# A change to a kernel

A Trainium2 kernel in raw Bass. Each change is traced through the code before it is run; then its result is given, and at the end why.

## The inputs

From the reference program:

~~~python
kernel_name = 'mk_gnn_ffn_d4_gnn_r32_c1dbd3'
~~~

The reference program's inputs, by name, type and shape:

~~~text
x: float32 [3125, 256]
src: int32 [50000]
dst: int32 [50000]
edge_type_6: int32 [50000]
edge_type_64: int32 [50000]
L0_gnn_query_emb: float32 [256]
L0_gnn_Wq: float32 [256, 256]
L0_gnn_bq: float32 [256]
L0_gnn_Wk: float32 [256, 256]
L0_gnn_bk: float32 [256]
L0_gnn_Wv: float32 [256, 256]
L0_gnn_bv: float32 [256]
L0_gnn_rel_w: float32 [64, 64]
L0_gnn_Wo: float32 [256, 256]
L0_gnn_bo: float32 [256]
L0_gnn_gamma: float32 [256]
L0_gnn_beta: float32 [256]
L0_ffn_router_w: float32 [8, 256]
L0_ffn_w1: float32 [8, 256, 256]
L0_ffn_b1: float32 [8, 256]
L0_ffn_w2: float32 [8, 256, 256]
L0_ffn_b2: float32 [8, 256]
L1_gnn_W: float32 [6, 256, 256]
L1_gnn_b: float32 [6, 256]
L1_gnn_in_proj_w: float32 [768, 256]
L1_gnn_in_proj_b: float32 [768]
L1_gnn_attn_out_w: float32 [256, 256]
L1_gnn_attn_out_b: float32 [256]
L1_gnn_proj_w: float32 [256, 256]
L1_gnn_proj_b: float32 [256]
L1_ffn_Wr: float32 [256, 8]
L1_ffn_br: float32 [8]
L1_ffn_ln_g: float32 [8, 256]
L1_ffn_ln_b: float32 [8, 256]
L1_ffn_W1: float32 [8, 256, 1024]
L1_ffn_b1: float32 [8, 1024]
L1_ffn_W2: float32 [8, 1024, 256]
L1_ffn_b2: float32 [8, 256]
L2_gnn_W: float32 [256, 256]
L2_gnn_b: float32 [256]
L2_ffn_Wr: float32 [256, 8]
L2_ffn_br: float32 [8]
L2_ffn_W1: float32 [8, 256, 256]
L2_ffn_b1: float32 [8, 256]
L2_ffn_g1: float32 [8, 256]
L2_ffn_be1: float32 [8, 256]
L2_ffn_m1: float32 [8, 256]
L2_ffn_v1: float32 [8, 256]
L2_ffn_W2: float32 [8, 256, 256]
L2_ffn_b2: float32 [8, 256]
L2_ffn_g2: float32 [8, 256]
L2_ffn_be2: float32 [8, 256]
L2_ffn_m2: float32 [8, 256]
L2_ffn_v2: float32 [8, 256]
L2_ffn_Wo: float32 [8, 256, 256]
L2_ffn_bo: float32 [8, 256]
L3_gnn_W: float32 [256, 256]
L3_gnn_b: float32 [256]
L3_ffn_sW1: float32 [256, 256]
L3_ffn_sb1: float32 [256]
L3_ffn_sW2: float32 [256, 128]
L3_ffn_sb2: float32 [128]
L3_ffn_sW3: float32 [128, 256]
L3_ffn_sb3: float32 [256]
L3_ffn_eW1: float32 [4, 256, 128]
L3_ffn_eb1: float32 [4, 128]
L3_ffn_eW2: float32 [4, 128, 64]
L3_ffn_eb2: float32 [4, 64]
L3_ffn_eW3: float32 [4, 64, 256]
L3_ffn_eb3: float32 [4, 256]
L3_ffn_gW: float32 [256, 4]
L3_ffn_gb: float32 [4]
~~~

## The kernel

This version passes the check below. Parts that the changes do not touch are left out, as marked.

~~~python
from contextlib import ExitStack
import numpy as np
import concourse.bass as bass
from concourse import mybir
F32 = mybir.dt.float32
I32 = mybir.dt.int32
U32 = mybir.dt.uint32
BF16 = mybir.dt.bfloat16
ALU = mybir.AluOpType
ACT = mybir.ActivationFunctionType
AX = mybir.AxisListType
ds = bass.ds
N = 3125
D = 256
K2 = D // 128
P = 125
T = N // P
G = 5
GT = T // G
# ... lines 20 to 31 left out
WR = R6 * WN
VB = 4
FAR = 1000000
class Env:
    def __init__(self, nc, a, out):
        self.nc, self.a, self.out, self.phase = nc, a, out, 0
    def row(self, name):
        return self.a[name].rearrange("(o d) -> o d", o=1)
def round_up(a, b):
    return -(-a // b) * b
VT = round_up(REAL + T - 1, VB)
# ... lines 43 to 48 left out
def tiles_of_batch(engine, tile_of_visit, k, tiles):
    return [engine.value_load(tile_of_visit[0:1, ds(k * VB + i, 1)], min_val=0, max_val=tiles - 1) for i in range(VB)]
RING = 8
# ... lines 52 to 61 left out
        self.env, self.batches = env, batches
        self.rows = env.ring
# ... lines 64 to 85 left out
        self.env = env
# ... lines 87 to 92 left out
    def sem(self):
        s = self.set[self.used]
        self.used += 1
        return s
# ... lines 97 to 101 left out
def sb(env, stack, name, shape, dt=F32):
    return stack.enter_context(env.nc.sbuf_tensor(f"{name}_{env.phase}", shape, dt))
def ps(env, stack, name, shape, dt=F32):
# ... lines 105 to 115 left out
def setup_phase(env, a):
    nc = env.nc
    ph = Phase(env)
    with ExitStack() as st:
# ... lines 120 to 148 left out
        with nc.Block() as block:
# ... lines 150 to 178 left out
            def _(v):
# ... lines 180 to 212 left out
                for j, (n, width, count, visits, out) in enumerate(passes):
                    for s, (w0, m) in enumerate(sets[j]):
                        at = key_col[j] + s
# ... lines 216 to 224 left out
                for j, (n, width, count, visits, out) in enumerate(passes):
# ... lines 226 to 231 left out
                    tiles = env.tile_of_visit if out is None else out.tile
# ... lines 233 to 264 left out
            def _(pe):
                pe.wait_ge(masked, 3)
                for j, (n, width, count, visits, out) in enumerate(passes):
                    for s, (w0, m) in enumerate(sets[j]):
                        at = key_col[j] + s
# ... lines 270 to 304 left out
def stats_phase(env, x, mean=None, rstd=None):
    nc = env.nc
    mean, rstd = mean or env.mean, rstd or env.rstd
    ph = Phase(env)
    with ExitStack() as st:
# ... lines 310 to 314 left out
        with nc.Block() as block:
# ... lines 316 to 333 left out
            def _(act):
                act.wait_ge(whole, 2)
                act.activation(std[:], mv[:, :, 1:2].rearrange("p t o -> p (t o)"), ACT.Sqrt,
                               bias=eps[:]).then_inc(rooted, 1)
def qkv_phase(env):
    nc = env.nc
    ph = Phase(env)
    a = env.a
    with ExitStack() as st:
        w_sb = sb(env, st, "w_sb", [128, K2, 3 * D])
        bias_bc = sb(env, st, "bias_bc", [P, 3 * D])
# ... lines 345 to 348 left out
        x_t = sb(env, st, "x_t", [128, T, K2 * P])
# ... lines 350 to 354 left out
        present, prepared, w_landed, bias_landed, query_landed, query_scaled = [ph.sem() for _ in range(6)]
        normed_made, turned, turned_out, kv_multiplied, kv_made, q_multiplied, q_made = [ph.sem() for _ in range(7)]
        kv_stored = [ph.sem() for _ in range(2)]
        with nc.Block() as block:
# ... lines 359 to 378 left out
            def _(v):
# ... lines 380 to 386 left out
                def keys_values(g):
                    if g >= 2:
                        v.wait_ge(kv_stored[g % 2], 16 * (g // 2))
                    for t in group(g):
                        v.wait_ge(kv_multiplied, t + 1)
                        v.tensor_tensor(kv_rows[:, t % (2 * GT), :], kv_ps[0:P, t % 2, :], bias_bc[:, D:3 * D], ALU.add).then_inc(kv_made, 1)
# ... lines 393 to 407 left out
                for t in range(T):
                    v.wait_ge(q_multiplied, t + 1)
                    v.tensor_tensor(env.q[:, t, :], q_ps[0:P, t % 2, 0:D], bias_bc[:, 0:D], ALU.add).then_inc(q_made, 1)
# ... lines 411 to 439 left out
            def _(act):
                act.wait_ge(prepared, 1)
                act.wait_ge(query_scaled, 1)
                moments.root(act, 0, eps[:])
                for g in range(G):
                    if g + 1 < G:
                        moments.root(act, g + 1, eps[:])
                    for t in group(g):
                        act.wait_ge(turned, t + 1)
                        for k in range(K2):
                            ins = act.activation(x_t[:, t, k * P:(k + 1) * P], turned_ps[:, t % 2, k * P:(k + 1) * P], ACT.Identity,
                                                 bias=query_s[:, k:k + 1])
                        ins.then_inc(turned_out, 1)
def project_phase(env, w, bias, cols, kind, out_table=None):
    nc = env.nc
    ph = Phase(env)
    banks = -(-cols // 512)
    with ExitStack() as st:
        w_sb = sb(env, st, "w_sb", [128, K2, cols])
        bias_bc = sb(env, st, "bias_bc", [P, cols])
        normed = sb(env, st, "normed", [P, GT, D])
        x_t = sb(env, st, "x_t", [128, GT, K2, P])
        rows = sb(env, st, "rows", [P, GT, cols])
# ... lines 463 to 468 left out
        added, rows_ready, stored = ph.sem(), ph.sem(), ph.sem()
        loads = 1 + (bias is not None) + (kind == "qkv")
        stores = 2 if kind == "qkv" else 1
        with nc.Block() as block:
            @block.sync
            def _(sp):
                ph.clear_other()
                sp.dma_start(w_sb[:], w).then_inc(w_landed, 16)
                if bias is not None:
                    sp.dma_start(bias_bc[:], bias).then_inc(w_landed, 16)
# ... lines 479 to 481 left out
                with sp.Fori(0, G) as g:
                    for i in range(GT):
                        sp.wait_ge(rows_ready, g * GT + i + 1)
# ... lines 485 to 492 left out
            def _(v):
# ... lines 494 to 497 left out
                with v.Fori(0, G) as g:
# ... lines 499 to 505 left out
                    for i in range(GT):
                        t = g * GT + i
                        v.wait_ge(multiplied, t + 1 + GT)
                        for b in range(banks):
                            s = slice(b * 512, min(cols, b * 512 + 512))
                            here = prod[0:P, i % 2, b, 0:s.stop - s.start]
# ... lines 512 to 517 left out
                        if kind == "qkv":
                            v.tensor_copy(env.q[:, ds(t, 1), :].rearrange("p o d -> p (o d)"),
                                          rows[:, i, 0:D]).then_inc(rows_ready, 1)
                        elif kind == "scaled":
                            v.tensor_scalar(rows[:, i, :], rows[:, i, :], env.scale[:, ds(t, 1)], None,
                                            ALU.mult).then_inc(rows_ready, 1)
                        else:
                            v.sem_inc(rows_ready, 1)
# ... lines 526 to 570 left out
def score_phase(env):
    nc = env.nc
    ph = Phase(env)
    batches = VT // VB
    with ExitStack() as st:
# ... lines 576 to 590 left out
        with nc.Block() as block:
# ... lines 592 to 600 left out
            def _(v):
# ... lines 602 to 610 left out
                def one_batch(k, slot, lap):
# ... lines 612 to 617 left out
                    v.tensor_tensor(terms[:].rearrange("p v (h d) -> p v h d", h=HEADS), k_rows,
                                    rel.unsqueeze(2).to_broadcast([128, VB, HEADS, HD]), ALU.add).then_inc(gather.freed, 1)
# ... lines 620 to 672 left out
def weights_phase(env):
    nc = env.nc
    ph = Phase(env)
    rows = HEADS * RUNS
    length = SPAN * 128
    groups = [(i, min(4, SPAN - i)) for i in range(0, SPAN, 4)]
    with ExitStack() as st:
# ... lines 680 to 700 left out
        with nc.Block() as block:
# ... lines 702 to 730 left out
            def _(act):
# ... lines 732 to 735 left out
                for g, (lo, n) in enumerate(groups):
                    s = slice(lo * 128, (lo + n) * 128)
                    act.wait_ge(lowered, g + 1)
                    act.activation(score[:, s], ahead[:, s], ACT.Exp, scale=HD ** -0.5).then_inc(weighed, 1)
            @block.vector
            def _(v):
# ... lines 742 to 746 left out
                v.tensor_copy(key_runs[:], env.rel_dst[:, 0:VT].rearrange("p (r i) -> p i r", i=SPAN).unsqueeze(2).to_broadcast(
# ... lines 748 to 794 left out
def attend_phase(env):
    nc = env.nc
    ph = Phase(env)
    batches = VT // VB
    deep = 8
    with ExitStack() as st:
        rows = sb(env, st, "v_rows", [128, deep, VB, D])
# ... lines 802 to 809 left out
        with nc.Block() as block:
            @block.sync
            def _(sp):
                ph.clear_other()
                for k in range(batches):
# ... lines 815 to 823 left out
            def _(pool):
                pool.memset(summand[:], 1.0).then_inc(cleared, 1)
                pool.wait_ge(cleared, 3)
                for k in range(batches):
                    slot = k % SLOTS
                    pool.wait_ge(landed[k % deep], 16 * (k // deep + 1))
                    if k >= SLOTS:
                        pool.wait_ge(multiplied, k - SLOTS + 1)
                    pool.tensor_tensor(summand[:, slot, :, 0:D].rearrange("p v (h d) -> p v h d", h=HEADS),
                                       rows[:, k % deep].rearrange("p v (h d) -> p v h d", h=HEADS),
                                       env.scores[:, k * VB:(k + 1) * VB, :].unsqueeze(3).to_broadcast([128, VB, HEADS, HD]),
# ... lines 835 to 846 stand in the diff
                v.memset(odd_sums[:], 0.0).then_inc(cleared, 1)
# ... lines 848 to 861 stand in the diff
            def _(act):
                act.wait_ge(cleared, 3)
                for k in range(batches):
                    if k >= SLOTS:
                        act.wait_ge(multiplied, k - SLOTS + 1)
                    act.activation(summand[:, k % SLOTS, :, D:D + HEADS], env.scores[:, k * VB:(k + 1) * VB, :], ACT.Copy).then_inc(copied, 1)
            @block.tensor
            def _(pe):
                for k in range(batches):
# ... lines 871 to 880 left out
class Cut:
    def __init__(self, unit):
        self.unit, self.tiles = unit, unit // 128
        self.units = round_up((2 * N + 8 * (unit - 1)) // unit, 4)
        self.most = -(-N // unit)
        self.rows = self.units * unit
        self.parts = self.rows // 128
CUTS = {"L0": Cut(256), "L1": Cut(128)}
class Route:
    def __init__(self, env, st, ph, count_ps, cut):
        self.env, self.count_ps, self.cut, ne = env, count_ps, cut, 8
# ... lines 892 to 895 left out
        self.row = sb(env, st, "row", [128, cut.parts])
# ... lines 897 to 913 left out
    def tensor(self, pe):
        env, cols = self.env, T * self.ne
# ... lines 916 to 918 left out
        pe.matmul(count_ps[0:P, 1, 0:cols], env.ones[0:P, 0:P], self.both[:].rearrange("p t e -> p (t e)"), start=True,
# ... lines 920 to 927 left out
    def vector(self, v, done, one_a, one_b, top, top2):
        env, ne = self.env, self.ne
# ... lines 930 to 949 left out
        done(v.tensor_tensor(self.over[:], self.limit[:].unsqueeze(1).to_broadcast([P, ne, self.cut.most]),
                             total.unsqueeze(2).to_broadcast([P, ne, self.cut.most]), ALU.is_lt))
        done(v.tensor_reduce(self.units[:], self.over[:], AX.X, ALU.add))
        done(v.tensor_copy(self.end[0][:], self.units[:]))
        at, step = 0, 1
        while step < ne:
            a, b = self.end[at], self.end[1 - at]
            done(v.tensor_copy(b[:, 0:step], a[:, 0:step]))
            done(v.tensor_tensor(b[:, step:ne], a[:, step:ne], a[:, 0:ne - step], ALU.add))
            at, step = 1 - at, 2 * step
        end = self.end[at]
        done(v.tensor_tensor(self.ended[:], end[0:1, :].unsqueeze(1).to_broadcast([1, self.cut.units, ne]),
                             env.iota[0:1, 0:self.cut.units].unsqueeze(2).to_broadcast([1, self.cut.units, ne]), ALU.is_le))
# ... lines 963 to 969 left out
        done(v.tensor_tensor(self.inside[:], self.inside[:], self.units[:].unsqueeze(1).to_broadcast([P, T, ne]), ALU.add))
# ... lines 971 to 979 left out
        for c in range(2):
            v.tensor_tensor(self.lo_hot[:, c], self.part_f[:, 1, c, :].unsqueeze(2).to_broadcast([P, T, 128]),
                            env.iota[0:P, 0:128].unsqueeze(1).to_broadcast([P, T, 128]), ALU.is_equal).then_inc(self.lo_made, 1)
# ... lines 983 to 989 left out
        row, tile = [self.count_ps[:, 0, j * self.cut.parts:(j + 1) * self.cut.parts] for j in range(2)]
# ... lines 991 to 993 left out
class TwoOfEight:
    def __init__(self, env, st, ph, count_ps, cut):
        self.env = env
# ... lines 997 to 1004 left out
    def vector(self, v, logit_ps, bias, least):
# ... lines 1006 to 1013 left out
        here = logit_ps[0:P, 0:T * 8].rearrange("p (t e) -> p t e", t=T)
# ... lines 1015 to 1041 left out
def group(g):
    return range(g * GT, (g + 1) * GT)
class Moments:
# ... lines 1045 to 1057 left out
    def root(self, act, g, eps):
        ts = slice(g * GT, (g + 1) * GT)
        act.wait_ge(self.joined, (g + 1) * GT)
        act.activation(self.std[:, ts], self.mv[:, ts, 1:2].rearrange("p t o -> p (t o)"), ACT.Sqrt, bias=eps).then_inc(self.rooted, 1)
# ... lines 1062 to 1067 left out
def message_router_phase(env):
    nc = env.nc
    ph = Phase(env)
    a = env.a
    with ExitStack() as st:
        w_sb = sb(env, st, "w_sb", [128, K2, D])
        w_r = sb(env, st, "w_r", [128, K2, 8])
        bias_bc = sb(env, st, "bias_bc", [P, D])
# ... lines 1076 to 1093 left out
        landed, tokens_stored, prepared = [ph.sem() for _ in range(3)]
# ... lines 1095 to 1098 left out
        with nc.Block() as block:
            @block.sync
            def _(sp):
                ph.clear_other()
                sp.dma_start(w_sb[:], a["L0_gnn_Wo"].rearrange("(k p) n -> p k n", p=128)).then_inc(w_landed, 16)
                sp.dma_start(bias_bc[:], env.row("L0_gnn_bo").to_broadcast([P, D])).then_inc(bias_landed, 16)
                sp.dma_start(gamma[:], env.row("L0_gnn_gamma").to_broadcast([P, D])).then_inc(landed, 16)
                sp.dma_start(beta[:], env.row("L0_gnn_beta").to_broadcast([P, D])).then_inc(landed, 16)
# ... lines 1107 to 1113 left out
            def _(pool):
                pool.memset(eps[:], 1e-5).then_inc(prepared, 1)
                pool.wait_ge(bias_landed, 16)
                for t in range(T):
# ... lines 1118 to 1120 left out
                    pool.tensor_tensor(own[:, t, :], own[:, t, :], bias_bc[:], ALU.add).then_inc(own_biased, 1)
# ... lines 1122 to 1125 left out
            def _(v):
# ... lines 1127 to 1134 left out
                v.reciprocal(env.norm2[:], root[:, 0, :]).then_inc(inverted, 1)
                v.reciprocal(env.norm3[:], root[:, 1, :]).then_inc(inverted, 1)
                v.wait_ge(ready, 5)
                def messages(g):
                    for t in group(g):
                        if t >= 2 * GT:
                            v.wait_ge(turned, t - 2 * GT + 1)
                        v.tensor_tensor(msg[:, t % (2 * GT), :].rearrange("p (h d) -> p h d", h=HEADS),
                                        env.sums[:, t, 0:D].rearrange("p (h d) -> p h d", h=HEADS),
                                        rden[:, t, :].unsqueeze(2).to_broadcast([P, HEADS, HD]), ALU.mult).then_inc(scaled, 1)
# ... lines 1145 to 1154 left out
                def gains(g):
# ... lines 1156 to 1158 left out
                    for t in group(g):
                        here = env.sums[:, t, 0:D]
                        v.scalar_tensor_tensor(out=here, in0=here, scalar=first.mv[:, t, 0:1], in1=gamma[:], op0=ALU.subtract,
                                               op1=ALU.mult).then_inc(gained, 1)
                    for t in group(g):
                        here = env.sums[:, t, 0:D]
# ... lines 1165 to 1240 left out
            def _(act):
                act.wait_ge(ready, 4)
                act.activation(root[:], degree[:], ACT.Sqrt).then_inc(rooted, 1)
                act.wait_ge(prepared, 1)
# ... lines 1245 to 1267 left out
def relation_router_phase(env):
    nc = env.nc
    ph = Phase(env)
    a = env.a
    with ExitStack() as st:
# ... lines 1273 to 1280 left out
        before = sb(env, st, "before", [P, 2 * GT, D])
# ... lines 1282 to 1292 left out
        w_landed, key_landed, tokens_stored, prepared = [ph.sem() for _ in range(4)]
        x_landed = [ph.sem() for _ in range(G)]
        o_landed = [ph.sem() for _ in range(G)]
        before_made, biased, turned, turned_out, mixed, h_out, projected, added = [ph.sem() for _ in range(8)]
        normed_made, again, again_out, logits_made, rows_made = [ph.sem() for _ in range(5)]
        with nc.Block() as block:
            @block.sync
            def _(sp):
# ... lines 1301 to 1311 left out
                sp.dma_start(proj_bc[:], env.row("L1_gnn_proj_b").to_broadcast([P, D])).then_inc(w_landed, 16)
                sp.dma_start(w_r[:], a["L1_ffn_Wr"].rearrange("(k p) e -> p k e", p=128)).then_inc(w_landed, 16)
                sp.dma_start(b_r[:], env.row("L1_ffn_br").to_broadcast([P, 8])).then_inc(w_landed, 16)
# ... lines 1315 to 1323 left out
            def _(pool):
                pool.memset(eps[:], 1e-5).then_inc(prepared, 1)
# ... lines 1326 to 1330 left out
            def _(v):
# ... lines 1332 to 1338 left out
                def outputs(g):
                    for t in group(g):
                        v.wait_ge(projected, t + 1)
# ... lines 1342 to 1369 left out
            def _(pe):
# ... lines 1371 to 1389 left out
                def project(t):
# ... lines 1391 to 1396 left out
                    mm.then_inc(projected, 1)
# ... lines 1398 to 1413 left out
                def route(g):
                    for t in group(g):
# ... lines 1416 to 1433 left out
            def _(act):
                act.wait_ge(prepared, 1)
# ... lines 1436 to 1441 left out
                def copy_mixed(t):
                    act.wait_ge(mixed, t + 1)
                    if t >= 3:
                        act.wait_ge(projected, t - 2)
                    for m in range(K2):
                        ins = act.activation(h_t[:, t % 3, m * P:(m + 1) * P], h_ps[:, t % 2, m * P:(m + 1) * P], ACT.Identity,
                                             bias=out_b[:, m:m + 1])
# ... lines 1449 to 1456 left out
                def route(g):
                    for t in group(g):
# ... lines 1459 to 1472 left out
def routed_experts_phase(env, kind):
    nc = env.nc
    ph = Phase(env)
    a = env.a
    cut = CUTS[kind]
    hidden = 1024 if kind == "L1" else D
    hc = hidden // 128
    n_slots, n_choice = 4, RING
    with ExitStack() as st:
        w1 = sb(env, st, "w1", [128, n_slots, K2, hidden])
        w2 = sb(env, st, "w2", [128, n_slots, hc, D])
        b1 = sb(env, st, "b1", [128, n_slots, hc])
        b2 = sb(env, st, "b2", [128, n_slots, D])
        ln = sb(env, st, "ln", [128, n_slots, 2, K2]) if kind == "L1" else None
        rows = sb(env, st, "rows", [128, n_slots, cut.tiles, D])
        x_e = sb(env, st, "x_e", [128, 2, K2, cut.unit])
        h = sb(env, st, "h", [128, 2, hc, cut.unit])
        y = sb(env, st, "y", [128, n_slots, cut.tiles, D])
        choice = sb(env, st, "choice", [128, n_choice, 2, D])
        eps = sb(env, st, "eps", [P, 1])
        normed = sb(env, st, "normed", [P, 2 * GT, D])
# ... lines 1494 to 1501 stand in the diff
        out_ps = ps(env, st, "out_ps", [128, cut.tiles, 512])
        moments = Moments(env, st, ph, "after")
        landed = [ph.sem() for _ in range(n_slots)]
# ... lines 1505 to 1511 stand in the diff
        for s in range(n_choice):
            env.gathered_base[s] = first_choice[s] + 32 * len(range(s, T, n_choice))
        parts = [(w1, f"{kind}_ffn_{'w' if kind == 'L0' else 'W'}1"), (w2, f"{kind}_ffn_{'w' if kind == 'L0' else 'W'}2")]
        loads = len(parts) + 2 + (2 if kind == "L1" else 0)
        with nc.Block() as block:
            @block.sync
            def _(sp):
                ph.clear_other()
                def load_weights(j, s):
                    e = sp.value_load(env.expert_of_unit[0:1, ds(j, 1)], min_val=0, max_val=7)
                    for tile, name in parts:
                        sp.dma_start(tile[:, s], a[name][ds(e, 1), :, :].rearrange("o (k p) n -> p (o k) n", p=128)).then_inc(landed[s], 16)
                    sp.dma_start(b1[:, s], a[f"{kind}_ffn_b1"][:, ds(e * hc, hc)]).then_inc(landed[s], 16)
                    if kind == "L1":
                        sp.dma_start(ln[:, s, 0], a["L1_ffn_ln_g"][:, ds(e * K2, K2)]).then_inc(landed[s], 16)
                        sp.dma_start(ln[:, s, 1], a["L1_ffn_ln_b"][:, ds(e * K2, K2)]).then_inc(landed[s], 16)
                    sp.dma_start(b2[:, s], a[f"{kind}_ffn_b2"][ds(e, 1), :].to_broadcast([128, D])).then_inc(landed[s], 16)
                def store(j, s):
                    sp.dma_start(env.y_slots[ds(j * cut.unit, cut.unit), :].rearrange("(c p) d -> p c d", p=128), y[:, s]).then_inc(stored[s], 16)
                for s in range(n_slots):
# ... lines 1532 to 1537 stand in the diff
                        sp.wait_ge(copied, j * cut.tiles + (cut.tiles + cut.tiles))
                        load_weights(j + n_slots, s)
                        store(j, s)
# ... lines 1541 to 1549 stand in the diff
                    if kind == "L0":
                        sp.wait_ge(x_made, (g + 1) * GT)
                        sp.dma_start(env.x_kept[:, g * GT:(g + 1) * GT, :], env.x[:, g * GT:(g + 1) * GT, :]).then_inc(moved, 16)
                    sp.wait_ge(rows_ready, (g + 1) * GT)
                    half = g % 2
                    sp.dma_start(rows_of(env.k_table, g), next_rows[:, half * GT:(half + 1) * GT, :]).then_inc(rows_stored[half], 16)
                for half in range(2):
                    sp.wait_ge(rows_stored[half], 16 * len(range(half, G, 2)))
                if kind == "L0":
                    sp.wait_ge(moved, 16 * G)
# ... lines 1560 to 1568 stand in the diff
                        pool.indirect_dma_start(rows[:, j % n_slots, c, :], None, env.token_table, bass.IndirectOffsetOnAxis(
                            env.token_of_slot[:, j * cut.tiles + c:j * cut.tiles + c + 1], 0)).then_inc(env.gathered[j % n_slots], 16)
                for s in range(n_slots):
                    pool.wait_ge(stored[s], 16 * (cut.units // n_slots) + 1)
                for t in range(T):
                    if t >= n_choice:
# ... lines 1575 to 1579 left out
            def _(pe):
                pe.sem_inc(finished, n_slots)
                pe.sem_inc(copied, cut.tiles)
                def turn(j, s, lap):
                    pe.wait_ge(env.gathered[s], first_gather[s] + 16 * cut.tiles * (lap + 1))
                    if j > 0:
                        pe.wait_ge(x_ready, j)
                    for c in range(cut.tiles):
# ... lines 1588 to 1591 left out
                def hidden_layer(j, s):
                    pe.wait_ge(x_ready, j + 1)
                    pe.wait_ge(landed[s], (j // n_slots + 1) * (16 * loads))
                    for m in range(hc):
                        pe.wait_ge(activated, j * hc + (m + 1))
                        for k in range(K2):
                            mm = pe.matmul(hidden_ps[:, (s * hc + m) % 4, 0:cut.unit], w1[:, s, k, m * 128:(m + 1) * 128],
                                           x_e[:, s % 2, k, :], start=k == 0, stop=k == K2 - 1)
                        mm.then_inc(multiplied, 1)
                def output(j, s):
                    pe.wait_ge(activated, j * hc + (hc + 4))
                    for c in range(cut.tiles):
                        pe.wait_ge(copied, j * cut.tiles + (c + 1))
# ... lines 1605 to 1608 left out
                def unit(j, s, lap):
                    hidden_layer(j, s)
                    turn(j + 1, (s + 1) % n_slots, lap + (s + 1) // n_slots)
                    output(j, s)
                turn(0, 0, 0)
                batch_loop(pe, cut.units - 1, 0, unit)
                hidden_layer(cut.units - 1, n_slots - 1)
                output(cut.units - 1, n_slots - 1)
                if kind == "L0":
                    return
                def project(t):
# ... lines 1620 to 1629 stand in the diff
                    pe.wait_ge(normed_made, t + 1)
                    if t >= 2:
                        pe.wait_ge(next_turned_out, t - 1)
                    for k in range(K2):
                        mm = pe.transpose(hidden_ps[:, t % 2, k * P:(k + 1) * P], normed[:, t % (2 * GT), k * 128:(k + 1) * 128],
                                          env.ident[0:P, 0:P])
                    mm.then_inc(next_turned, 1)
# ... lines 1637 to 1641 left out
            def _(act):
                act.sem_inc(activated, 4)
                def expert_input(j, s, lap):
                    act.wait_ge(turned, j + 1)
                    if kind == "L1":
                        act.wait_ge(landed[s], lap * (16 * loads) + 16 * loads)
                        for k in range(K2):
                            ins = act.activation(x_e[:, s % 2, k, :], turn_ps[:, k * cut.unit:(k + 1) * cut.unit], ACT.Identity,
                                                 bias=ln[:, s, 1, k:k + 1], scale=ln[:, s, 0, k:k + 1])
# ... lines 1651 to 1653 left out
                def hidden_values(j, s):
                    act.wait_ge(landed[s], (j // n_slots + 1) * (16 * loads))
                    act.wait_ge(finished, j * cut.tiles + (n_slots - cut.tiles))
                    for m in range(hc):
                        act.wait_ge(multiplied, j * hc + (m + 1))
                        act.activation(h[:, s % 2, m, :], hidden_ps[:, (s * hc + m) % 4, 0:cut.unit], ACT.Gelu,
                                       bias=b1[:, s, m:m + 1]).then_inc(activated, 1)
                def unit(j, s, lap):
                    hidden_values(j, s)
                    expert_input(j + 1, (s + 1) % n_slots, lap + (s + 1) // n_slots)
# ... lines 1664 to 1677 stand in the diff
                        act.wait_ge(normed_made, t + 1)
                        if kind == "L0":
                            if t % GT == 0 and g >= 2:
                                act.wait_ge(rows_stored[g % 2], 16 * (g // 2))
                            act.activation(next_rows[:, at, :], normed[:, at, :], ACT.Identity, bias=env.ones[0:P, 0:1]).then_inc(rows_ready, 1)
                        else:
                            act.wait_ge(next_turned, t + 1)
# ... lines 1685 to 1694 stand in the diff
                        finish(g - 1)
                finish(G - 1)
            @block.vector
            def _(v):
                def copy_out(j, s, lap):
                    v.wait_ge(stored[s], lap * 16 + 1)
                    v.wait_ge(landed[s], lap * (16 * loads) + 16 * loads)
                    for c in range(cut.tiles):
# ... lines 1703 to 1710 stand in the diff
                            if c == 1:
                                v.wait_ge(first_added, t + 1)
                            v.scalar_tensor_tensor(out=env.x[:, t, :], in0=choice[0:P, s, c, :], scalar=env.gate_of_choice[:, c, t:t + 1],
                                                   in1=env.x[:, t, :], op0=ALU.mult, op1=ALU.add).then_inc(made, 1)
                    moments.sum_up(v, g, x_made, lambda t: env.x[:, t, :])
                def normalise(g):
                    moments.invert(v, g)
                    for t in group(g):
                        at = t % (2 * GT)
                        if t >= 2 * GT:
# ... lines 1721 to 1729 stand in the diff
PIECES = ((0, 320), (320, GN - 320))
def wide_tail_phase(env):
    nc = env.nc
    ph = Phase(env)
    a = env.a
    ne, ring, outs, hc = 8, 2, 3, D // 128
    slots = ne * G
    pieces = 4 * hc
    with ExitStack() as st:
        w = [[sb(env, st, f"w{e}_{n}", [128, K2, D]) for n in range(3)] for e in range(ne)]
        w_next = sb(env, st, "w_next", [128, K2, D])
# ... lines 1741 to 1750 left out
        x_t = sb(env, st, "x_t", [128, K2, N])
# ... lines 1752 to 1758 left out
        hidden_ps = ps(env, st, "hidden_ps", [128, ring, 512])
# ... lines 1760 to 1762 left out
        params_landed, small_landed, next_landed, stored = [ph.sem() for _ in range(4)]
        w_landed = [ph.sem() for _ in range(ne)]
        prepared, updated, summed, aggregated, rooted, inverted = [ph.sem() for _ in range(6)]
        bn_rooted, folded, normed_made, turned, turned_out, logits_made = [ph.sem() for _ in range(6)]
        chain, lowered, exped, gated, biased, bias_added = [ph.sem() for _ in range(6)]
        multiplied, activated, finished, mixed, projected, rows_ready = [ph.sem() for _ in range(6)]
        smalls = [(w_r[:], a["L2_ffn_Wr"].rearrange("(k p) e -> p k e", p=128)),
                  (b_r[:], env.row("L2_ffn_br").to_broadcast([P, ne])), (last[:], a["L2_ffn_bo"])]
# ... lines 1771 to 1774 left out
        def group(g):
            return range(g * GT, (g + 1) * GT)
        with nc.Block() as block:
            @block.sync
            def _(sp):
# ... lines 1780 to 1787 left out
                sp.dma_start(w_next[:], a["L3_gnn_W"].rearrange("(k p) n -> p k n", p=128)).then_inc(next_landed, 16)
                for g in range(G):
                    sp.wait_ge(rows_ready, (g + 1) * GT)
# ... lines 1791 to 1794 left out
            def _(pool):
                pool.memset(eps[:, 0:1], 1e-5).then_inc(prepared, 1)
                pool.memset(eps[:, 1:2], 1e-3).then_inc(prepared, 1)
            @block.vector
            def _(v):
                def update(t):
                    v.scalar_tensor_tensor(out=env.x[:, t, :], in0=env.node_sums[:, t, :], scalar=env.norm2[:, t:t + 1],
# ... lines 1802 to 1810 left out
                def normalise(g, again):
# ... lines 1812 to 1814 left out
                    for i, t in enumerate(group(g)):
# ... lines 1816 to 1822 left out
                def wide(col):
                    return col[:].unsqueeze(2).to_broadcast([P, GT, ne])
                def choose(g):
                    v.wait_ge(logits_made, g + 1)
                    done(v.tensor_tensor(logits[:], side_ps[0:P, 0:GT * ne].rearrange("p (t e) -> p t e", t=GT),
                                         b_r[:].unsqueeze(1).to_broadcast([P, GT, ne]), ALU.add))
# ... lines 1829 to 1834 left out
                def mix(n):
                    g, e = divmod(n, ne)
                    v.wait_ge(gated, g + 1)
                    for i, t in enumerate(group(g)):
# ... lines 1839 to 1848 left out
                def scale(g):
                    for t in group(g):
                        v.wait_ge(projected, t + 1)
                        v.tensor_scalar(env.node_sums[:, t, :], side_ps[0:P, 0:D], env.norm3[:, t:t + 1], None,
                                        ALU.mult).then_inc(rows_ready, 1)
# ... lines 1854 to 1859 left out
                v.wait_ge(prepared, 2)
# ... lines 1861 to 1870 left out
                for j in "12":
                    gain, shift = raw["g" + j][:], raw["b" + j][:]
# ... lines 1873 to 1912 left out
            def _(pe):
# ... lines 1914 to 1936 left out
                def bias(g, i):
# ... lines 1938 to 1944 left out
                def project(g, i):
                    t = g * GT + i
                    pe.wait_ge(turned_out, first_next[g] + i + 1)
                    if t == 0:
                        pe.wait_ge(next_landed, 16)
                        pe.wait_ge(bias_added, T)
                    else:
                        pe.wait_ge(rows_ready, t)
                    for k in range(K2):
                        mm = pe.matmul(side_ps[0:P, 0:D], x_t[:, k, t * P:(t + 1) * P], w_next[:, k, :], start=k == 0, stop=k == K2 - 1)
                    mm.then_inc(projected, 1)
# ... lines 1956 to 1980 left out
                def output(n, i):
                    e, at = n % ne, n * GT + i
                    if i in (0, 2):
                        pe.wait_ge(activated, n * pieces + (3 if i == 0 else 4) * hc)
                    if at >= outs:
                        pe.wait_ge(mixed, at - outs + 1)
# ... lines 1987 to 2015 left out
            def _(act):
                def root(again, lo, hi):
                    act.wait_ge(aggregated, again * T + hi)
                    act.activation(std[:, again, lo:hi], mv[:, again, lo:hi, 1:2].rearrange("p t o -> p (t o)"), ACT.Sqrt,
                                   bias=eps[0:P, 0:1]).then_inc(rooted, 1)
# ... lines 2021 to 2048 left out
                def piece(n, layer, c, m, j):
# ... lines 2050 to 2052 left out
                    act.activation(h[layer][:, m, lo:lo + size], hidden_ps[:, j % ring, 0:size], ACT.Relu,
                                   bias=raw[f"b{layer + 1}"][:, col:col + 1],
                                   scale=raw[f"g{layer + 1}"][:, col:col + 1]).then_inc(activated, 1)
                act.wait_ge(prepared, 2)
                act.wait_ge(params_landed, 16 * len(raw))
                for j in "12":
                    act.activation(raw["v" + j][:], raw["v" + j][:], ACT.Sqrt, bias=eps[:, 1:2]).then_inc(bn_rooted, 1)
# ... lines 2060 to 2077 left out
class QuadGather:
    def __init__(self, env, st, ph, table, index_of_chunk, over, multiplied):
        self.env, self.table, self.index_of_chunk, self.over, self.multiplied = env, table, index_of_chunk, over, multiplied
        self.index = sb(env, st, "index", [128, SLOTS, CHUNKS], I32)
        self.rows = sb(env, st, "gathered_rows", [128, SLOTS * CHUNKS, D])
        self.indexed = ph.sem()
        self.rows_ready = ph.sem()
# ... lines 2085 to 2106 left out
    def sync(self, sp):
        for q in range(QUADS):
            sp.wait_ge(self.env.gathered[q % SLOTS], self.landed(q))
            sp.sem_inc(self.rows_ready, self.over.per_quad)
def gather_sum_phase(env, table, index_of_chunk, over, sums, rows, step, clear=True):
    nc = env.nc
    ph = Phase(env)
# ... lines 2114 to 2116 left out
    with ExitStack() as st:
# ... lines 2118 to 2124 left out
        with nc.Block() as block:
# ... lines 2126 to 2133 left out
            def _(act):
                gather.scalar(act, 0, SLOTS)
                if clear:
                    act.activation(sums[0:rows, half:over.count, :], env.ones[0:rows, 0:1].unsqueeze(2).to_broadcast(
                        [rows, over.count - half, D]), ACT.Copy, scale=0.0).then_inc(cleared, 1)
                gather.scalar(act, SLOTS, QUADS)
            @block.vector
            def _(v):
# ... lines 2142 to 2150 left out
                for g in range(groups):
# ... lines 2152 to 2155 left out
                    tiles = [v.value_load(over.tile[0:1, g * step + i:g * step + i + 1], min_val=0, max_val=over.count - 1)
                             for i in range(step)]
                    for i in range(step):
# ... lines 2159 to 2162 left out
                        here = sums[0:rows, ds(tiles[i], 1), :].rearrange("p o c -> p (o c)")
                        v.tensor_tensor(here, here, sum_ps[0:rows, k % banks, 0:D], ALU.add).then_inc(summed, 1)
# ... lines 2165 to 2189 left out
def compose_phase(env):
    nc = env.nc
    ph = Phase(env)
    bias_rows = env.composed[0:R6 * K2, 0, 1, 0:128]
    raw = env.composed[:, :, 0, 0:K2 * D].rearrange("p r (k n) -> p r k n", k=K2)
    with ExitStack() as st:
        in_w = sb(env, st, "in_w", [128, K2, 3 * D])
        w_t = sb(env, st, "w_t", [128, K2, D])
        shift = sb(env, st, "shift", [128, R6, K2])
# ... lines 2199 to 2268 left out
def relation_attention_phase(env):
    nc = env.nc
    ph = Phase(env)
# ... lines 2272 to 2279 left out
    with ExitStack() as st:
# ... lines 2281 to 2302 left out
        turned, s_t_made, projected, qk_out, scored, masked, gathered = [ph.sem() for _ in range(7)]
# ... lines 2304 to 2309 left out
        with nc.Block() as block:
# ... lines 2311 to 2334 left out
            def _(pe):
# ... lines 2336 to 2359 left out
                def compare(g, p):
# ... lines 2361 to 2363 left out
                    for i, j in enumerate(pair(g, p)):
                        for h in range(HEADS):
                            f = slice((h % 2) * HD, (h % 2 + 1) * HD)
                            at = (i * 2 + h // 2) * WR
# ... lines 2368 to 2411 left out
            def _(act):
# ... lines 2413 to 2422 left out
                def copy_projected(g, q):
# ... lines 2424 to 2429 left out
                    act.activation(
                        (q_t if m < 2 else k_t)[g % 2][:, m % 2, 0:w, r * WN:(r + 3) * WN].rearrange("p j (r n) -> p r j n", r=3),
                        qk_ps[:, n % 2, 0:3 * WR].rearrange("p (r j n) -> p r j n", r=3, j=SW)[:, :, 0:w, :], ACT.Identity,
                        bias=bias_col[:, m:m + 1]).then_inc(qk_out, 1)
# ... lines 2434 to 2520 left out
def small_tail_phase(env):
    nc = env.nc
    ph = Phase(env)
# ... lines 2524 to 2529 left out
    with ExitStack() as st:
        bias_bc = sb(env, st, "bias_bc", [P, D])
# ... lines 2532 to 2540 left out
        x_t = sb(env, st, "x_t", [128, K2, N])
# ... lines 2542 to 2561 left out
        hidden_ps = ps(env, st, "hidden_ps", [128, ring, 512])
# ... lines 2563 to 2566 left out
        prepared, scaled, bent, updated, summed, aggregated = [ph.sem() for _ in range(6)]
# ... lines 2568 to 2582 left out
        def tile_of(g, i):
            return g * GT + i
        with nc.Block() as block:
# ... lines 2586 to 2605 left out
            def _(v):
# ... lines 2607 to 2641 left out
                def choose(g):
                    v.wait_ge(logits_made, (g + 1) * GT)
                    here = logit_ps[0:P, g * GT * ne:(g + 1) * GT * ne].rearrange("p (t e) -> p t e", t=GT)
# ... lines 2645 to 2700 left out
            def _(pe):
# ... lines 2702 to 2752 left out
                def output(n, i):
                    g, k = divmod(n, 5)
                    _, _, d1, d2 = sizes[k]
                    at = n * GT + i
# ... lines 2757 to 2788 left out
            def _(act):
# ... lines 2790 to 2822 left out
                def piece(n, layer, c, m, j):
# ... lines 2824 to 2827 left out
                    if layer == 0:
                        act.activation(h1[:, m, lo:lo + size], hidden_ps[:, j % ring, 0:size], ACT.Relu,
                                       bias=b1[which][:, (e or 0) + m:(e or 0) + m + 1]).then_inc(activated, 1)
# ... lines 2831 to 2852 left out
    env.gates = sb(env, st, "gates", [P, T, 8])
    rows_all = sb(env, st, "rows_all", [128, 2 * KEPT_RING * VB if ring else T, D])
    env.rows = rows_all[0:P, 0:T, :]
    if ring:
        env.ring = rows_all[:].rearrange("p (s v two) d -> p s v (two d)", v=VB, two=2)
    env.gate_of_choice = sb(env, st, "gate_of_choice", [P, 2, T])
    env.slots = sb(env, st, "slots", [128, 2, T], I32)
    env.expert_of_unit = sb(env, st, "expert_of_unit", [1, max(c.units for c in CUTS.values())], I32)
    env.token_of_slot = sb(env, st, "token_of_slot", [128, max(c.parts for c in CUTS.values())], I32)
def build(nc, a, out):
    env = Env(nc, a, out)
    with ExitStack() as st:
        env.sem_sets = [[st.enter_context(nc.semaphore(f"set{s}_{i}")) for i in range(48)] for s in range(2)]
        env.gathered = [st.enter_context(nc.semaphore(f"gathered_{s}")) for s in range(RING)]
        env.gathered_base = [0] * RING
        env.mean = sb(env, st, "mean", [P, T])
        env.rstd = sb(env, st, "rstd", [P, T])
        env.norm2 = sb(env, st, "norm2", [P, T])
        env.norm3 = sb(env, st, "norm3", [P, T])
        env.ident = sb(env, st, "ident", [128, 128])
        env.ones = sb(env, st, "ones", [128, 128])
        env.iota = sb(env, st, "iota", [128, VT_PAD])
        env.part = sb(env, st, "part", [128, 1])
        env.quads = Visits(env, st, "quads", P, T, 1, False)
        env.pairs = Visits(env, st, "pairs", WN, NW, 2, True)
        env.src_of_chunk = sb(env, st, "src_of_chunk", [128, QUADS, CHUNKS], I32)
        env.quad_key_kept = nc.dram_tensor("quad_key_kept", (128, env.quads.visits, CHUNKS), F32).ap()
        env.k_table = nc.dram_tensor("k_table", (N, D), F32).ap()
        env.kv_table = nc.dram_tensor("kv_table", (N, 2 * D), F32).ap()
        env.v_kept = nc.dram_tensor("v_kept", (VT // VB, 128, VB, D), F32).ap()
        env.x_kept = nc.dram_tensor("x_kept", (P, T, D), F32).ap()
        env.o_table = nc.dram_tensor("o_table", (NS * SW * WN, D), F32).ap()
        env.windows_kept = nc.dram_tensor("windows_kept", (WR, MOVED, D), F32).ap()
        env.token_table = nc.dram_tensor("token_table", (N, D), F32).ap()
        env.y_slots = nc.dram_tensor("y_slots", (max(c.rows for c in CUTS.values()), D), F32).ap()
        x_stack = ExitStack()
        env.tile_of_visit = sb(env, x_stack, "tile_of_visit", [1, VT_PAD], I32)
        env.src_of_visit = sb(env, x_stack, "src_of_visit", [128, VT_PAD], I32)
        env.rel_dst = sb(env, x_stack, "rel_dst", [128, VT_PAD])
        env.type64 = sb(env, x_stack, "type64", [128, VT_PAD])
        env.x = sb(env, x_stack, "x", [P, T, D])
# ... lines 2894 to 2915 left out
        env.x = sb(env, x_stack, "x", [P, T, D])
        env.quads.key = sb(env, x_stack, "quads_key", [128, env.quads.visits, CHUNKS])
# ... lines 2918 to 2958 left out
~~~

## The check

Each version is built for the chip and then run in the instruction-level simulator with its race detector on. The run must end, and the outputs must be finite and agree with the reference within bounds. A version can fail by a data race, a semaphore race, a deadlock, NaN or inf, wrong values, a read of memory that it has not written, or a refusal by the build. The simulator fills memory that was never written with NaN and refuses most reads of bytes that still belong to an earlier tile.

## Change 1, to the kernel above

~~~diff
--- before.py
+++ after.py
@@ -835,12 +835,18 @@
                                        ALU.mult).then_inc(weighed, 1)
             @block.vector
             def _(v):
+                def tile_of(k, i):
+                    return v.value_load(env.tile_of_visit[0:1, k * VB + i:k * VB + i + 1], min_val=0, max_val=T - 1)
                 def add(k, tiles):
+                    following = []
                     for i in range(VB):
                         if k * VB + i >= 2:
                             v.wait_ge(summed, k * VB + i - 1)
                         here = sum_of[i % 2][:, ds(tiles[i], 1), :].rearrange("p o c -> p (o c)")
                         v.tensor_tensor(here, here, ps_sum[0:P, k % 2, i, 0:VC], ALU.add).then_inc(summed, 1)
+                        if k + 1 < batches:
+                            following.append(tile_of(k + 1, i))
+                    return following
                 def hits(k):
                     make_hits(v, env, hit[:, k % SLOTS], env.rel_dst, 128, k).then_inc(hits_made, 1)
                 v.memset(env.sums[:], 0.0).then_inc(cleared, 1)
@@ -848,14 +854,12 @@
                 v.wait_ge(cleared, 3)
                 for k in range(SLOTS):
                     hits(k)
-                tiles = tiles_of_batch(v, env.tile_of_visit, 0, T)
+                tiles = [tile_of(0, i) for i in range(VB)]
                 for k in range(batches):
                     v.wait_ge(multiplied, k + 1)
                     if k + SLOTS < batches:
                         hits(k + SLOTS)
-                    add(k, tiles)
-                    if k + 1 < batches:
-                        tiles = tiles_of_batch(v, env.tile_of_visit, k + 1, T)
+                    tiles = add(k, tiles)
                 v.wait_ge(summed, batches * VB)
                 v.tensor_tensor(env.sums[:], env.sums[:], odd_sums[:], ALU.add)
             @block.scalar
@@ -1494,8 +1498,8 @@
         next_rows = sb(env, st, "next_rows", [P, 2 * GT, D])
         if kind == "L1":
             w_next = sb(env, st, "w_next", [128, K2, D])
-            next_bias = sb(env, st, "next_bias", [1, D])
-            nothing = sb(env, st, "nothing", [P, 1])
+            bias_bc = sb(env, st, "bias_bc", [P, D])
+            shift = env.rows
             x_t = sb(env, st, "x_t", [128, 3, K2 * P])
         turn_ps = ps(env, st, "turn_ps", [128, K2 * cut.unit])
         hidden_ps = ps(env, st, "hidden_ps", [128, 4, 512])
@@ -1505,7 +1509,7 @@
         stored = [ph.sem() for _ in range(n_slots)]
         turned, x_ready, multiplied, activated, finished, copied = [ph.sem() for _ in range(6)]
         first_added, x_made, normed_made, rows_ready, prepared, next_landed, moved = [ph.sem() for _ in range(7)]
-        next_turned, next_turned_out, projected = [ph.sem() for _ in range(3)]
+        next_turned, next_turned_out, projected, shift_made = [ph.sem() for _ in range(4)]
         rows_stored = [ph.sem() for _ in range(2)]
         first_gather = list(env.gathered_base)
         first_choice = [b + 16 * cut.tiles * len(range(s, cut.units, n_slots)) * (s < n_slots) for s, b in enumerate(first_gather)]
@@ -1532,6 +1536,9 @@
                     sp.sem_inc(stored[s], 1)
                 for s in range(n_slots):
                     load_weights(s, s)
+                if kind == "L1":
+                    sp.dma_start(bias_bc[:], env.row("L2_gnn_b").to_broadcast([P, D])).then_inc(next_landed, 16)
+                    sp.dma_start(w_next[:], a["L2_gnn_W"].rearrange("(k p) n -> p k n", p=128)).then_inc(next_landed, 16)
                 with sp.Fori(0, cut.units // n_slots - 1) as it:
                     for s in range(n_slots):
                         j = it * n_slots + s
@@ -1541,9 +1548,6 @@
                 for s in range(n_slots):
                     sp.wait_ge(copied, (cut.units - n_slots + s) * cut.tiles + 2 * cut.tiles)
                     store(cut.units - n_slots + s, s)
-                if kind == "L1":
-                    sp.dma_start(w_next[:], a["L2_gnn_W"].rearrange("(k p) n -> p k n", p=128)).then_inc(next_landed, 16)
-                    sp.dma_start(next_bias[:], env.row("L2_gnn_b")).then_inc(next_landed, 16)
                 def rows_of(table, g):
                     return table[g * GN:(g + 1) * GN, :].rearrange("(t p) d -> p t d", p=P)
                 for g in range(G):
@@ -1560,9 +1564,11 @@
             @block.gpsimd
             def _(pool):
                 pool.memset(eps[:], 1e-5).then_inc(prepared, 1)
-                if kind == "L1":
-                    pool.memset(nothing[:], 0.0).then_inc(prepared, 1)
                 for j in range(cut.units):
+                    if kind == "L1" and j == 3 * n_slots:
+                        pool.wait_ge(next_landed, 32)
+                        pool.tensor_tensor(shift[:], bias_bc[:].unsqueeze(1).to_broadcast([P, T, D]),
+                                           env.norm2[:].unsqueeze(2).to_broadcast([P, T, D]), ALU.mult).then_inc(shift_made, 1)
                     if j >= n_slots:
                         pool.wait_ge(turned, j - n_slots + 1)
                     for c in range(cut.tiles):
@@ -1620,10 +1626,9 @@
                     here = hidden_ps[0:P, 2 + t % 2, 0:D]
                     if t >= 2:
                         pe.wait_ge(rows_ready, t - 1)
-                    pe.matmul(here, env.ones[0:1, 0:P], next_bias[:], start=True, stop=False)
                     pe.wait_ge(next_turned_out, t + 1)
                     for k in range(K2):
-                        mm = pe.matmul(here, x_t[:, t % 3, k * P:(k + 1) * P], w_next[:, k, :], start=False, stop=k == K2 - 1)
+                        mm = pe.matmul(here, x_t[:, t % 3, k * P:(k + 1) * P], w_next[:, k, :], start=k == 0, stop=k == K2 - 1)
                     mm.then_inc(projected, 1)
                 pe.wait_ge(next_landed, 32)
                 for t in range(T):
@@ -1664,14 +1669,7 @@
                 expert_input(0, 0, 0)
                 batch_loop(act, cut.units - 1, 0, unit)
                 hidden_values(cut.units - 1, n_slots - 1)
-                act.wait_ge(prepared, 2 if kind == "L1" else 1)
-                def scale(t):
-                    at = t % (2 * GT)
-                    if t % GT == 0 and t >= 2 * GT:
-                        act.wait_ge(rows_stored[t // GT % 2], 16 * (t // GT // 2))
-                    act.wait_ge(projected, t + 1)
-                    act.activation(next_rows[:, at, :], hidden_ps[0:P, 2 + t % 2, 0:D], ACT.Identity, bias=nothing[:],
-                                   scale=env.norm2[:, t:t + 1]).then_inc(rows_ready, 1)
+                act.wait_ge(prepared, 1)
                 def finish(g):
                     for t in group(g):
                         at = t % (2 * GT)
@@ -1685,10 +1683,6 @@
                             if t >= 3:
                                 act.wait_ge(projected, t - 2)
                             act.activation(x_t[:, t % 3, :], hidden_ps[:, t % 2, 0:K2 * P], ACT.Copy).then_inc(next_turned_out, 1)
-                            if t % GT > 0:
-                                scale(t - 1)
-                            if t % GT == GT - 1:
-                                scale(t)
                 for g in range(G):
                     moments.root(act, g, eps[:])
                     if g > 0:
@@ -1703,8 +1697,17 @@
                         v.wait_ge(finished, j * cut.tiles + (c + 1 + n_slots))
                         v.tensor_tensor(y[:, s, c, :], out_ps[:, c, 0:D], b2[:, s], ALU.add).then_inc(copied, 1)
                 batch_loop(v, cut.units, 0, copy_out)
+                def scale(t):
+                    at = t % (2 * GT)
+                    if t % GT == 0 and t >= 2 * GT:
+                        v.wait_ge(rows_stored[t // GT % 2], 16 * (t // GT // 2))
+                    v.wait_ge(projected, t + 1)
+                    v.scalar_tensor_tensor(out=next_rows[:, at, :], in0=hidden_ps[0:P, 2 + t % 2, 0:D], scalar=env.norm2[:, t:t + 1],
+                                           in1=shift[:, t, :], op0=ALU.mult, op1=ALU.add).then_inc(rows_ready, 1)
                 def combine(g):
                     for t in group(g):
+                        if kind == "L1" and g > 0:
+                            scale(t - GT)
                         s = t % n_choice
                         v.wait_ge(env.gathered[s], first_choice[s] + 32 * (t // n_choice + 1))
                         for c, made in enumerate((first_added, x_made)):
@@ -1721,9 +1724,14 @@
                             v.wait_ge(rows_ready if kind == "L0" else next_turned, t - 2 * GT + 1)
                         v.tensor_scalar(normed[:, at, :], env.x[:, t, :], moments.mv[:, t, 0:1], moments.rstd[:, t:t + 1],
                                         ALU.subtract, ALU.mult).then_inc(normed_made, 1)
+                if kind == "L1":
+                    v.wait_ge(shift_made, 1)
                 for g in range(G):
                     combine(g)
                     normalise(g)
+                if kind == "L1":
+                    for t in group(G - 1):
+                        scale(t)
                 if kind == "L0":
                     v.tensor_copy(env.mean[:], moments.mv[:, :, 0:1].rearrange("p t o -> p (t o)"))
                     v.tensor_copy(env.rstd[:], moments.rstd[:])
~~~

### Trace

1. Hunks in order.
 - Attend phase, vector: `tiles_of_batch` is replaced by one `value_load` per tile. Loads for batch k+1 are issued inside `add(k, tiles)`. Touches `env.tile_of_visit`, registers, `summed`.
 - Routed experts, buffers: `next_bias` [1, D] and `nothing` [P, 1] go. `bias_bc` [P, D] comes in, and `shift = env.rows` aliases a persistent buffer.
 - Semaphores: `shift_made` is added.
 - Sync: the loads of `bias_bc` and `w_next` move from after the stores to before the unit loop, on `next_landed`.
 - Pool: the `nothing` memset goes. At j == 12 Pool writes `shift` and increments `shift_made`.
 - PE: the bias matmul goes, and the first data matmul takes `start=k == 0`. Banks 2 and 3 of `hidden_ps`.
 - Scalar: `scale` and its calls go, and the `prepared` wait becomes 1.
 - Vector: `scale(t)` is added, called as `scale(t - GT)` in `combine(g)` for g > 0 and for the last group after the loop. A wait on `shift_made` is added.

2. Attend loads. For k = 0, i = 0 the add uses `tiles[0]`, then `tile_of(1, 0)` loads column 4. For i = 3 it loads column 7. At most 4 old and 4 new values are held, as when the old code loaded a fresh list while `tiles` was bound. On the last batch `k + 1 < batches` is false and an empty list is returned, which nothing uses. The `summed` waits are unchanged: visit n waits for n - 1, so the same parity accumulator is finished two visits later. The index order is the same. Closed.

3. Does `shift` have room and a first writer? `env.rows = rows_all[0:P, 0:T, :]` is [125, 25, 256], the shape the Pool operation writes. `bias_bc` adds 1024 bytes per partition and `next_bias` frees 1024, with `nothing` freed too, so the space sum does not grow. Pool writes all of `shift`; vector waits `shift_made >= 1` before any `scale`. The printed lines of this phase hold no other use of `env.rows`; some Pool, PE and scalar lines are left out.

4. Are the Pool operands landed? `pool.wait_ge(next_landed, 32)` needs both DMAs in full, 16 + 16. The Trainium skill's DMA page says only the full increments mean all data landed; 32 is the total of the two. `env.norm2` is allocated in `build` and written in `message_router_phase`. All operands are in SBUF, so GpSimd may read and write them. For L1 the unit is 128: (6250 + 1016) // 128 = 56, rounded to 56 units, so j = 12 occurs. The sync loads wait on nothing in the loop, so Pool cannot hang here.

5. The `prepared` total is now 1 from `eps`, and scalar waits for 1. `shift_made` is one more semaphore in a set of 48; the printed ones of this phase come to 4 + 4 + 6 + 7 + 4 + 2 = 27 plus those of `Moments`. Closed.

6. PE group. With the bias matmul gone, `start=k == 0` clears the bits on the first data matmul, and k = 1 adds. The Trainium skill's PSUM page requires the first matmul of a group to do that. The value is prod * norm2 + bias * norm2, equal to (prod + bias) * norm2. The vector instruction has one PSUM tensor input and `shift` in SBUF, which is legal. PE reuses bank 2 + t % 2 after `rows_ready >= t - 1`, which is `scale(t - 2)`.

7. Does the new place of `scale` keep the engines moving? First vector trip for g = 0: `combine(0)` has no scale. Its `moments.sum_up(v, 0, ...)` supplies group 0, and `normalise(0)` follows `moments.invert(v, 0)`, which needs scalar's `moments.root(act, 0, eps[:])`, waiting for `joined >= 5`. This passes, and `normed_made` reaches 5.

8. Vector for g = 1: the first instruction of `combine(1)` is `scale(0)`, with `v.wait_ge(projected, 1)`. `projected` is incremented only by `mm.then_inc(projected, 1)` in PE's `project(t)`. For t = 0 that is preceded by `pe.wait_ge(next_turned_out, 1)`. `next_turned_out` is incremented by scalar's copy to `x_t` inside `finish(g)`.

9. When does scalar reach `finish(0)`? Its loop is `for g in range(G): moments.root(act, g, eps[:])`, `if g > 0: finish(g - 1)`. So the order is root(0), root(1), finish(0). `root` for g = 1 has `act.wait_ge(self.joined, (g + 1) * GT)`, hence `joined >= 10`.

10. Who takes `joined` from 5 to 10? The body of `sum_up` is left out, but the only call for group 1 is `moments.sum_up(v, g, x_made, ...)` at the end of `combine(1)`, after the tile loop. It summarises `env.x` tiles 5 to 9, which that same loop makes after `scale(0)`. Nothing printed can supply group 1 before then.

11. The ring is closed: vector at `scale(0)` waits for `projected` 1; PE at `project(0)` waits for `next_turned_out` 1; scalar at `root(1)` waits for `joined` 10; `joined` needs vector past `scale(0)`. Could left-out PE lines break it? They only place the `project` calls; `project(0)` itself carries the wait whichever order they use. In the old code scaling was on scalar within `finish`, so vector's `combine(1)` never waited on `projected` and `root(1)` could be met.

12. Remaining places. In the tail, `scale` for tiles 20 to 24 would follow `normalise(4)`, by which point root(4) is met and finish(4) can run; that part has no ring. The `rows_stored` waits at t = 10 want 16, for a store of group 0 by sync that follows `rows_ready >= 5`; no ring of its own. L0 skips all `scale` calls and is unaffected.

13. Weighing: the sharing of `env.rows` and the register loads show no fault. The ring of step 11 depends on no timing and arises in the L1 experts phase on every schedule. The forecast is a hang there, with vector, PE and scalar all stopped, before any result of that phase is stored in `env.k_table`.

Verdict before the run: it deadlocks (chance of passing: 3 in 100).

### Result

The version deadlocked.

~~~text
DeadlockException: Deadlock detected!
simulate(): machine quiescent with 26 timeline(s) still parked — deadlock:
  core 0 I-53834: parked on SemWait { wait: SyncWait { sync_type: semaphore, id: 169, ant_name: Some("set1_21"), wait_mode: sem_ge_imm, wait_value: Some(5), wait_reg: None }, receive_overhead_ns: 0 }
  core 0 I-54159: parked on SemWait { wait: SyncWait { sync_type: semaphore, id: 167, ant_name: Some("set1_19"), wait_mode: sem_ge_imm, wait_value: Some(6), wait_reg: None }, receive_overhead_ns: 8 }
  core 0 I-56492: parked on SemWait { wait: SyncWait { sync_type: semaphore, id: 174, ant_name: Some("set1_26"), wait_mode: sem_ge_imm, wait_value: Some(1), wait_reg: None }, receive_overhead_ns: 29 }
  core 0 I-57920: parked on SemWait { wait: SyncWait { sync_type: semaphore, id: 149, ant_name: Some("set1_1"), wait_mode: sem_ge_imm, wait_value: Some(10), wait_reg: None }, receive_overhead_ns: 8 }
  core 0 I-58301: parked on SemWait { wait: SyncWait { sync_type: semaphore, id: 175, ant_name: Some("set1_27"), wait_mode: sem_ge_imm, wait_value: Some(1), wait_reg: None }, receive_overhead_ns: 7 }
[cut]
~~~

## Trying a fix

Step 11 found this ring. By the order of `ph.sem()`, `set1_27` at 1 is `projected` in `scale(0)`, `set1_26` at 1 is `next_turned_out` in `project(0)`, and `set1_1` at 10 is likely `joined` in `root(1)`. A repair must scale group g - 1 after `normalise(g)`.

~~~diff
--- before.py
+++ after.py
@@ -1707,6 +1707,4 @@
                 def combine(g):
                     for t in group(g):
-                        if kind == "L1" and g > 0:
-                            scale(t - GT)
                         s = t % n_choice
                         v.wait_ge(env.gathered[s], first_choice[s] + 32 * (t // n_choice + 1))
@@ -1730,4 +1728,7 @@
                     combine(g)
                     normalise(g)
+                    if kind == "L1" and g > 0:
+                        for t in group(g - 1):
+                            scale(t)
                 if kind == "L1":
                     for t in group(G - 1):
~~~

`combine(1)` and `normalise(1)` no longer wait for `projected`, so `joined` reaches 10, `finish(0)` runs, and `normed_made` reaches 10 before `scale(0)`. PE can therefore transpose tiles of group 1 ahead of `project(4)`, should its left-out calls lag. Scale order, PSUM banks, counts and space stay as they were. The remaining risk is a fault the hang hid, such as another use of `env.rows` in left-out lines. Chance of passing: 86 in 100.

The patched version passed the check.

The pass confirms that moving the calls out of `combine(g)` cures the ring; no run of the patched version on a chip is shown. It gives up the alternation of `scale(t - GT)` with group g's tiles. "A repair must scale group g - 1 after `normalise(g)`" is too strong: placing the calls behind `sum_up` already breaks step 11's ring, and going behind `normalise(g)` matters only if the left-out PE calls put `project(4)` after the transposes of tile 5. The semaphore names assume four in `Moments`, also left out. The parked wait for one `next_turned_out` need not stand in `project(0)`: the transposes of tile 2 wait for the same count. If they come before `project(0)`, the ring closes there in the same way.

## Why change 1 failed

The rule comes from the code: on each of the three engines the wait stands ahead of the increment that the next engine in the ring needs. Before the change, scaling sat in `finish` on scalar, so vector's `combine(1)` had no wait on `projected`, and scalar's running `root(1)` before `finish(0)` was harmless. A chip would hang too; no chip run is shown.

The trace in hindsight. The forecast was right, by the right cause. Step 11 decided it, from the facts of steps 8 to 10. Step 10 rested on the left-out body of `sum_up`; the parked wait at 10 supports it. Step 11 also allowed for left-out PE lines, and the parked wait for one `next_turned_out` fits PE stopped in `project(0)`, or at the transposes of tile 2 ahead of it. Step 13 named vector, PE and scalar; two further printed waits, likely sync and Pool, hang behind them. The patched version keeps the shared `env.rows` and the register loads, and its pass agrees with steps 2 and 3.

To carry over. When work moves to another engine, follow its new wait through each engine to the increment, and check whether any engine on the way first waits for an increment that the engine that now waits makes only after that wait.
